# A change to a kernel

A Trainium2 kernel in raw Bass. Each change is traced through the code before it is run; then its result is given, and at the end why.

## The inputs

From the reference program:

~~~python
kernel_name = 'mk_seq_postln_d1_jaxref_r8_20e676'
_drawn_inputs = setup_inputs
def setup_inputs(seed: int=0):
    np.random.seed(seed)
    _w = jnp.asarray
    def _L0_attn_setup():
        import jax, jax.numpy as jnp
        import numpy as np
        N_HEAD = 32
        ROPE_BASE = 10000.0
        def _rope_cos_sin(T, n_elem, dtype):
            theta = 1.0 / ROPE_BASE ** (jnp.arange(0, n_elem, 2, dtype=dtype) / n_elem)
            seq_idx = jnp.arange(T, dtype=dtype)
            idx_theta = jnp.outer(seq_idx, theta)
            idx_theta2 = jnp.concatenate([idx_theta, idx_theta], axis=-1)
            return (jnp.cos(idx_theta2), jnp.sin(idx_theta2))
        def _apply_rope(x, cos, sin):
            d2 = x.shape[-1] // 2
            rot = jnp.concatenate([-x[..., d2:], x[..., :d2]], axis=-1)
            return x * cos + rot * sin
        key = jax.random.key(seed)
        k1, k2, k3, k4 = jax.random.split(key, 4)
        B, T, C = (1, 256, 512)
        s_in = 1.0 / np.sqrt(C)
        return {'x': jax.random.normal(k1, (B, T, C), jnp.float32), 'w_attn': jax.random.normal(k2, (3 * C, C), jnp.float32) * s_in, 'w_proj': jax.random.normal(k3, (C, C), jnp.float32) * s_in, 'adapter_wte': jax.random.normal(k4, (10, C), jnp.float32), 'gating': jnp.ones((1,), jnp.float32)}
    _L0_attn_in = _L0_attn_setup()
    def _L0_ffn_setup():
        import jax, jax.numpy as jnp
        import numpy as np
        TOP_K = 2
        SCALING = 32.0 / 64.0
        key = jax.random.key(seed)
        ks = jax.random.split(key, 6)
        Bsz, S, Din, Dout, R, E = (4, 256, 512, 512, 64, 16)
        x = jax.random.normal(ks[0], (Bsz, S, Din), dtype=jnp.float32)
        base_w = jax.random.normal(ks[1], (Dout, Din), dtype=jnp.float32) * 0.02
        base_b = jax.random.normal(ks[2], (Dout,), dtype=jnp.float32) * 0.02
        A = jax.random.normal(ks[3], (R, Din), dtype=jnp.float32) * (1.0 / np.sqrt(Din))
        B = jax.random.normal(ks[4], (E, Dout, R), dtype=jnp.float32) * 0.02
        router_w = jax.random.normal(ks[5], (E, Din), dtype=jnp.float32) * 0.02
        return {'x': x, 'base_w': base_w, 'base_b': base_b, 'A': A, 'B': B, 'router_w': router_w}
    _L0_ffn_in = _L0_ffn_setup()
    _d = {'L0_attn_x': _L0_attn_in['x'], 'L0_attn_w_attn': _L0_attn_in['w_attn'], 'L0_attn_w_proj': _L0_attn_in['w_proj'], 'L0_attn_adapter_wte': _L0_attn_in['adapter_wte'], 'L0_attn_gating': _L0_attn_in['gating'], 'L0_ffn_base_w': _L0_ffn_in['base_w'], 'L0_ffn_base_b': _L0_ffn_in['base_b'], 'L0_ffn_A': _L0_ffn_in['A'], 'L0_ffn_B': _L0_ffn_in['B'], 'L0_ffn_router_w': _L0_ffn_in['router_w']}
    _x0 = _d['L0_attn_x']
    _d['L0_attn_x'] = jax.random.normal(jax.random.fold_in(jax.random.key(seed), 1), (2, 1024, 512), dtype=_x0.dtype)
    del _x0
    return _d
def setup_inputs(seed=0):
    import zlib
    import numpy as np
    out = dict(_drawn_inputs(seed))
    spreads = {}
    factors = {'L0_ffn_base_b': 3.179}
    for name, (base, spread) in spreads.items():
        noise = np.random.default_rng([zlib.crc32(name.encode()), seed]).standard_normal(out[name].shape)
        drawn = base * np.exp(spread * noise) if base else spread * noise
        out[name] = jnp.asarray(drawn.astype(out[name].dtype))
    for name, factor in factors.items():
        out[name] = (out[name] * factor).astype(out[name].dtype)
    return out
~~~

## The kernel

This version passes the check below. Parts that the changes do not touch are left out, as marked.

~~~python
from contextlib import ExitStack
import concourse.bass as bass
from concourse import mybir
F32 = mybir.dt.float32
F32R = mybir.dt.float32r
I32 = mybir.dt.int32
ALU = mybir.AluOpType
ACT = mybir.ActivationFunctionType
AX = mybir.AxisListType
NB, T, C, H = 2, 1024, 512, 32
HD = C // H
J = 10
E, R = 16, 64
P = 128
CC = C // P
TT = 512
NTT = T // TT
BANK = 512
HG = 4
GB = H // HG
G = NB * GB
QT = T // P
PARTS = 2
TERMS = [(0, 0), (1, 0), (0, 1)]
KR = len(TERMS) * HD
KX = KR + 2
HALF = P // 2
NEG = -3.0e38
VW = 32
# ... lines 30 to 32 left out
HEAD = {"y_added": 2, "unit_full": 4, "unit_read": 8, "roped": 2, "part_low": 2,
        "value_read": 2, "adapter_shifted": 2, "x_high": 2, "x_low": 2, "pst0": 16, "pst1": 16}
# ... lines 35 to 45 left out
NMB = len(MAX_BANKS)
NMX = HG * NMB
LEAD = 8
ROWS_LAG = 2
NORM_LAG = 3
NORM = [(0, 4), (4, 4)]
STEPS = [(0, 0), (0, 3), (0, 1), (0, 2)] + [(1, kb) for kb in (0, 7, 1, 6, 2, 5, 3, 4)]
NS = len(STEPS)
LAST_STEP = [max(n for n in range(NS) if STEPS[n][0] == hf) for hf in range(2)]
SCORE_BANKS = HG * NS
SCORE_BUFS, MAX_BUFS, PT_BUFS = 3, 4, 6
DIAGONAL = [n for n in range(NS) if STEPS[n][1] // 4 == STEPS[n][0]]
def queries(st):
    hf, kb = STEPS[st]
# ... lines 60 to 62 left out
def max_of(w):
    pr, r = divmod(w, 2 * NMB)
# ... lines 65 to 82 left out
SLOTS = NMX + 3
def place_slots():
    first, norm_at, calc_at, rows_at, slot, tiles = [], [], None, None, 0, 0
    for c in range(SCORE_BANKS):
# ... lines 87 to 90 left out
        for _ in range(PAIRS_AT.count(c)):
# ... lines 92 to 96 left out
            slot, tiles = slot + 2, tiles + 2
    assert slot == SLOTS and tiles == NMX
    return first + [SLOTS], norm_at, calc_at, rows_at
FIRST, NORM_AT, CALC_AT, ROWS_AT = place_slots()
# ... lines 101 to 104 left out
    if slot in NORM_AT:
# ... lines 106 to 112 left out
def use_of(g, slot):
    return USE0[g] + sum(held(g, n) for n in range(slot))
def norm_use(g, i):
    if i == 0:
        return use_of(g, NORM_AT[1])
    return use_of(g + 1, NORM_AT[0]) if g + 1 < G else USE0[G]
NORM_USES = [norm_use(_g, i) for _g in range(G) for i in range(len(NORM))]
# ... lines 120 to 126 stand in the diff
Y_BANK, PROJ_BANK, X_BANK, ROUTER_BANK, FF_BANK = 3, 4, 5, 2, (7, 6)
CW = [("w_projT", 0), ("base_wT", 0), ("B_T", 0), ("B_T", CC)]
def runs(pick):
    out, r = [], 0
    while r < len(TERMS):
# ... lines 132 to 134 left out
        out.append((r, n, TERMS[r][pick]))
        r += n
    return out
LOADS = 2 * (len(runs(0)) + len(runs(1)))
SOFT_ORDER = [(0, 0), (1, 0), (0, 1), (2, 0), (1, 1), (3, 0), (2, 1), (3, 1)]
SOFT_STEPS = (1, 4)
# ... lines 141 to 146 stand in the diff
    with eng.Fori(0, NTC // 2 - 3) as i:
        for k in range(2):
# ... lines 149 to 151 left out
def build(nc, d):
    with ExitStack() as ctx:
        def sem(name):
            return ctx.enter_context(nc.semaphore(name))
        def psum(name, cols, dt=F32):
            return ctx.enter_context(nc.psum_tensor(name, [P, cols], dt))
        def sb(stack, name, shape, dt=F32):
            return stack.enter_context(nc.sbuf_tensor(name, shape, dt))
        q_parts = nc.dram_tensor("q_parts", (NB * H, PARTS, HD, T), F32, kind="Internal").ap()
        k_parts = nc.dram_tensor("k_parts", (NB * H, PARTS, HD, T), F32, kind="Internal").ap()
        ident = sb(ctx, "ident", [P, P])
        ones = sb(ctx, "ones", [4 * QT, P], F32R)
# ... lines 164 to 166 left out
        mneg = sb(ctx, "mneg", [P, 2, 2, 2 * QT], F32R)
# ... lines 168 to 170 left out
        with ExitStack() as a:
# ... lines 172 to 174 left out
            xh, xl = [None, None], [None, None]
# ... lines 176 to 183 stand in the diff
            gate = sb(a, "gate", [P, 1])
# ... lines 185 to 189 left out
            with ExitStack() as a0:
                at_raw = sb(a0, "at_raw", [P, CC, J])
                ath = sb(a0, "ath", [P, CC, 80], F32R)
                atl = sb(a0, "atl", [P, CC, 80], F32R)
# ... lines 194 to 208 left out
        qs, ks = [None] * 3, [None] * 3
# ... lines 210 to 212 left out
        vb = [sb(bc, f"vb{i}", [P, QT, HG, VW]) for i in range(3)]
        yts = sb(bc, "yts", [P, T])
        rden = sb(bc, "rden", [P, QT, HG])
        ynew = sb(bc, "ynew", [P, QT, HG, HD])
        yrow = [sb(bc, f"yrow{i}", [P, BANK]) for i in range(len(NORM))]
        def rows_of(buf, i, dt=F32R):
# ... lines 219 to 231 stand in the diff
            wbl = sb(c, "wbl", [P, 8, C], F32R)
            xth = [sb(c, f"xth{i}", [P, CC, P], F32R) for i in range(2)]
            xtl = [sb(c, f"xtl{i}", [P, CC, P], F32R) for i in range(2)]
            bias = sb(c, "bias", [P, C])
# ... lines 236 to 238 left out
        def half(i, dt=None):
            return bank[i // 2][:, 512 * (i % 2):512 * (i % 2) + 512]
# ... lines 241 to 252 left out
        def S(name):
            if name not in s:
                s[name] = sem(name)
            return s[name]
        def three(pe, out, lh, ll, rh, rl, first, last):
            pe.matmul(out, lh, rh, start=first, stop=False)
            pe.matmul(out, ll, rh, start=False, stop=False)
            return pe.matmul(out, lh, rl, start=False, stop=last)
        NU = 4
        NV = 12
        TILES = NB * NTT
# ... lines 264 to 267 left out
        wst = [v_flat[:, i * CC * C:(i + 1) * CC * C].rearrange("p (c n) -> p c n", c=CC) for i in range(4)]
        WEIGHTS = [(wph[:], wpl[:]), (wfh, wfl), (wbh0, wbl[:, 0:CC]), (wbh1, wbl[:, CC:])]
# ... lines 270 to 283 stand in the diff
            sp.nop().then_inc(S("pst1"), HEAD["pst1"])
            def load_w(i):
                cs_, n0 = W_PIECES[i]
                sp.dma_start(w_raw[:, cs_, n0:n0 + C], wT_d[:, cs_, n0:n0 + C]).then_inc(S(f"w{i}_ld"), 16)
# ... lines 288 to 301 left out
            def load_x(b, u, tau, hf):
                sp.wait_ge(S("x_high"), HEAD["x_high"] + 2 * tau + hf)
                sp.wait_ge(S("x_low"), HEAD["x_low"] + 2 * tau + hf)
                sp.dma_start(xs[:], xT_d[:, 2 * hf:2 * hf + 2, b * T + u * TT:b * T + (u + 1) * TT]).then_inc(S("x_ld"), 16)
            def store_unit(b, u, tau, j):
                n = 4 * tau + j
                dst = (q_parts if j < 2 else k_parts)[bass.ds(b * H + (j % 2) * 16, 16)]
                sp.wait_ge(S("part_low"), HEAD["part_low"] + n + 1)
                for r in range(PARTS):
                    for hf in range(2):
                        sp.dma_start(dst[:, r, 8 * hf:8 * hf + 8, u * TT:(u + 1) * TT],
                                     part[j % 2][:, r, hf, :].bitcast(F32)).then_inc(S(f"pst{j % 2}"), 16)
# ... lines 314 to 332 stand in the diff
                    tau = NTT * b + u
                    more = tau + 1 < TILES
# ... lines 335 to 350 stand in the diff
                name, k0 = CW[n]
                sp.dma_start(wst[n], d[name].rearrange("(c p) n -> p c n", p=P)[:, k0:k0 + CC]).then_inc(S(f"cw{n}_ld"), 16)
            def sp_group(g):
                if g + 2 < G:
                    load_group(g + 2)
                if g == SPLIT_GROUP - 1:
                    sp.wait_ge(S("v_built"), GB)
# ... lines 358 to 393 left out
        def _(gp):
# ... lines 395 to 399 left out
                gp.tensor_tensor(part[j % 2][:, 1], rope[j % 2][:], part[j % 2][:, 0], ALU.subtract).then_inc(S("part_low"), 1)
            def normalise(g, i):
                q0, nq = NORM[i]
                k = len(NORM) * g + i
                src = yrow[i][:, 0:nq * P].rearrange("p (q h e) -> p q h e", q=nq, h=HG)
# ... lines 405 to 412 left out
            def build_v(g):
                if g >= 3:
                    gp.wait_ge(S("pv_done"), NS * (g - 2))
                gp.wait_ge(S("v_set"), 6)
                gp.tensor_copy(vb[g % 3][:, :, :, 0:HD], v_all[:, g].rearrange("p q (h e) -> p q h e", e=HD)
# ... lines 418 to 431 stand in the diff
                gp.wait_ge(S("y_added"), HEAD["y_added"] + len(NORM) * GB)
                gp.tensor_copy(ytile[t].rearrange("p (g n) -> p g n", g=GB), y_all[:, 0:GB, t, :]).then_inc(S("y_tile"), 1)
            def split_proj(c_):
                gp.wait_ge(S("cw0_ld"), 16)
                gp.tensor_copy(wph[:, c_], wst[0][:, c_]).then_inc(S("wp_high"), 1)
                gp.wait_ge(S("wp_high"), c_ + 1)
                gp.tensor_tensor(wpl[:, c_], wst[0][:, c_], wph[:, c_], ALU.subtract).then_inc(S("wp_low"), 1)
# ... lines 439 to 481 left out
            drive_tiles(gp, gp_c)
        @block.scalar
        def _(act):
            act.nop().then_inc(S("value_read"), HEAD["value_read"])
            act.nop().then_inc(S("x_high"), HEAD["x_high"])
# ... lines 487 to 499 stand in the diff
                act.wait_ge(S("roped"), HEAD["roped"] + n + 1)
                act.wait_ge(S(f"pst{j % 2}"), HEAD[f"pst{j % 2}"] + 16 * 4 * (2 * tau + j // 2))
                act.copy(part[j % 2][:, 0], rope[j % 2][:]).then_inc(S("part_high"), 1)
            def evac(tau, w, out, src):
                act.wait_ge(S("value_full"), NV * tau + w + 1)
                act.copy(out, src).then_inc(S("value_read"), 1)
# ... lines 506 to 518 left out
            for b in range(NB):
                for u in range(NTT):
                    tau = NTT * b + u
                    def v_out(a_):
                        return v_all[:, bass.ds(b * GB, GB), u * 4 + a_, :]
                    def y_out(a_):
# ... lines 525 to 561 stand in the diff
                act.wait_ge(S("pv_done"), NS * g + LAST_STEP[i] + 1)
                if g > 0:
                    act.wait_ge(S("max_full"), norm_use(g - 1, i) + 1)
                act.copy(yts[:, i * BANK:(i + 1) * BANK], values_out).then_inc(S("y_copied"), 1)
            def copy_out(g, i):
                act.wait_ge(S("max_full"), norm_use(g, i) + 1)
# ... lines 568 to 570 left out
            def act_group(g):
                for c in range(SCORE_BANKS):
                    st, h = divmod(c, HG)
                    if c in norm_chunk(g):
                        back, i = NORM_OF[norm_chunk(g).index(c)]
                        if g + back >= 0:
                            copy_out(g + back, i)
                    n, k = g * SCORE_BANKS + c, NS * g + st
                    if c == copy_at(g)[0]:
# ... lines 580 to 586 stand in the diff
                        act.wait_ge(S("pv_done"), k - PT_BUFS + 1)
                    act.wait_ge(S("score_full"), n + 1)
                    act.activation(pt[k % PT_BUFS][:, h, 0:width(st)], half(n % SCORE_BUFS)[:, 0:width(st)],
                                   ACT.Exp, scale=float(HD) ** -0.5).then_inc(S("exp_done"), 1)
            def high_b(n):
                act.wait_ge(S(f"cw{n}_ld"), 16)
                act.wait_ge(S("score_full"), G * SCORE_BANKS)
# ... lines 594 to 598 left out
            def tile_y(t, m):
                if ahead(t - 1):
                    act.wait_ge(S("y_transposed"), t - 1)
                bb, qt = t >> 3, t & 7
# ... lines 603 to 644 left out
        def _(ve):
            ve.nop().then_inc(S("unit_read"), HEAD["unit_read"])
            ve.nop().then_inc(S("roped"), HEAD["roped"])
            ve.nop().then_inc(S("adapter_shifted"), HEAD["adapter_shifted"])
            ve.nop().then_inc(S("x_low"), HEAD["x_low"])
# ... lines 650 to 657 stand in the diff
                                 xh[m][:, 2 * hf:2 * hf + 2], ALU.subtract).then_inc(S("x_low"), 1)
            x_low(0, 0, 0)
            w_low(0)
            x_low(0, 0, 1)
            w_low(1)
# ... lines 663 to 726 left out
            def max_bank(g, w, use):
                pr, par, pieces = max_of(w)
                h = 2 * par + pr
                ve.wait_ge(S("max_full"), use + 1)
                src, m = max_out(use), g % 3
                col, last = 0, None
                for qt, k0, nk in pieces:
                    blk = src[:, col:col + nk * P]
                    if k0 + nk == qt + 1:
                        last = ve.tensor_tensor_reduce(blk, blk, cmask[:, BANK - nk * P:], 1.0, NEG, ALU.add, ALU.max,
                                                       mx[m][:, 0, h, qt:qt + 1])
                    else:
                        last = ve.tensor_reduce(mx[m][:, 1, h, qt:qt + 1], blk, AX.X, ALU.max)
                    col += nk * P
                last.then_inc(S("max_read"), 1)
            def max_rows(g, use):
                ve.wait_ge(S("max_read"), reads_before(use))
                ve.tensor_reduce(mall[:], mx[g % 3][:].rearrange("p s h q -> p (h q) s"), AX.X, ALU.max
                                 ).then_inc(S("max_joined"), 1)
                ve.wait_ge(S("max_joined"), g + 1)
                rows = mall[:].rearrange("p (a n) -> p a n", a=2)
                ve.tensor_scalar(mneg[:, :, 0], rows, -1.0, None, ALU.mult).then_inc(S("max_neg_high"), 1)
                ve.wait_ge(S("max_neg_high"), g + 1)
                ve.scalar_tensor_tensor(out=mneg[:, :, 1], in0=rows, scalar=-1.0, in1=mneg[:, :, 0],
                                        op0=ALU.mult, op1=ALU.subtract).then_inc(S("max_negated"), 1)
            def copy_rows(g, use):
                ve.wait_ge(S("max_full"), use + 1)
                ve.tensor_copy(mrow[g % 3][:], max_out(use)[0:2 * HG * QT, 0:P]
                               ).then_inc(S("max_read"), 1)
            ve.wait_ge(S("mask_ld"), 16)
            ve.wait_ge(S("max_cleared"), 4)
            for b in range(NB):
                for u in range(NTT):
                    tau = NTT * b + u
                    rotate(tau, u, 0)
# ... lines 762 to 783 stand in the diff
                k = len(NORM) * g + i
# ... lines 785 to 787 left out
                src = yrow[i][:, 0:nq * P].rearrange("p (q h e) -> p q h e", q=nq, h=HG)
# ... lines 789 to 976 left out
        def _(pe):
# ... lines 978 to 995 stand in the diff
                o = j * 256 + hf * P
                for c_ in range(CC):
# ... lines 998 to 1006 stand in the diff
                return last
# ... lines 1008 to 1020 stand in the diff
                pe.wait_ge(S("roped"), HEAD["roped"] + 4 * tau + 2)
# ... lines 1022 to 1029 stand in the diff
                                         akbd[:, hg, hf].rearrange("p h j -> p (h j)"), start=(hf == 0), stop=(hf == 1))
                last.then_inc(S("adapter_scores"), 1)
            def a_trans(tau, a_, w):
                out = v_use(tau, w)
                pe.wait_ge(S("adapter_step"), SOFT_TILE * tau + soft_before(a_, 1) + SOFT_STEPS[1])
                src = pa[a_][:].rearrange("p h j -> p (h j)")
                for i in range(4):
                    last = pe.transpose(out[0:80, i * P:(i + 1) * P], src[:, 80 * i:80 * i + 80], ident[:])
                last.then_inc(S("value_full"), 1)
            def a_out(tau, a_, w):
                out = v_use(tau, w)
                pe.wait_ge(S("value_read"), HEAD["value_read"] + NV * tau + w - 1)
                for i in range(4):
                    last = pe.matmul(out[:, i * P:(i + 1) * P], pat[a_ % 2][:, i], avbd[:, i], start=True, stop=True)
                last.then_inc(S("value_full"), 1)
            def free_bank(use):
                if use >= USE0[G - 1]:
                    pe.wait_ge(S("max_read"), reads_before(MAX_TOTAL))
                    pe.wait_ge(S("out_copied"), NORM_USES.index(use))
                elif use < NMX + 1:
                    if use >= 2:
                        pe.wait_ge(S("max_read"), use - 1)
                elif use <= NMX + MAX_BUFS:
                    pe.wait_ge(S("max_read"), NMX - 1 if (use % MAX_BUFS) != 3 else NMX + 1)
                elif use - MAX_BUFS in NORM_USES:
                    pe.wait_ge(S("out_copied"), NORM_USES.index(use - MAX_BUFS) + 1)
                else:
                    pe.wait_ge(S("max_read"), reads_before(use - MAX_BUFS) + 1)
                return max_out(use)
            def score(g, c):
                st, h = divmod(c, HG)
                (_, kb), (q0, q1) = STEPS[st], queries(st)
# ... lines 1062 to 1138 stand in the diff
                out = free_bank(norm_use(g, i))
                for q in range(nq):
                    last = pe.transpose(out[:, q * P:(q + 1) * P], yts[:, (q0 + q) * P:(q0 + q + 1) * P], ident[:])
                last.then_inc(S("max_full"), 1)
            def weighted(g, st):
# ... lines 1144 to 1150 left out
                if st in DIAGONAL:
                    pe.wait_ge(S("diag_masked"), 8 * g + DIAGONAL.index(st) + 1)
                else:
                    pe.wait_ge(S("exp_done"), g * SCORE_BANKS + HG * (st + 1))
                src = pt[(NS * g + st) % PT_BUFS]
                for h in range(HG):
                    last = pe.matmul(values_out[VW * h:VW * h + VW, q0 - hf * BANK:], vb[g % 3][:, kb, h, :],
# ... lines 1158 to 1165 stand in the diff
                            back, i = NORM_OF[NORM_AT.index(slot)]
                            trans_out(g + back, i)
                        elif slot == ROWS_AT:
# ... lines 1169 to 1175 stand in the diff
                    if g == G - 1:
                        first_tiles(c)
                    score(g, c)
                    if g > 0 and c + SCORE_BANKS in values_at(g - 1):
# ... lines 1180 to 1192 stand in the diff
                    pe.wait_ge(S("max_read"), reads_before(MAX_TOTAL))
                    pe.wait_ge(S("out_copied"), len(NORM) * (G - 1) - 1)
                if ahead(t):
                    pe.wait_ge(S("y_low"), t)
                for c_ in range(CC):
# ... lines 1198 to 1312 left out
    qk = w[:2 * C].reshape(2, 2, 16, 2, 8, C).transpose(0, 1, 3, 2, 4, 5).reshape(2 * C, C)
# ... lines 1314 to 1333 left out
~~~

## The check

Each version is built for the chip and then run in the instruction-level simulator with its race detector on. The run must end, and the outputs must be finite and agree with the reference within bounds. A version can fail by a data race, a semaphore race, a deadlock, NaN or inf, wrong values, a read of memory that it has not written, or a refusal by the build. The simulator fills memory that was never written with NaN and refuses most reads of bytes that still belong to an earlier tile.

## Change 1, to the kernel above

~~~diff
--- before.py
+++ after.py
@@ -120,7 +120,11 @@
 def reads_before(use):
     return use - sum(n < use for n in NORM_USES)
 NTC = NB * QT
-EARLY = (16, 26)
+EARLY = (14, 20)
+EARLY_AT = [[(1, 1), (1, 3), (2, 1), (2, 2), (3, 0), (3, 1), (3, 3)], [(1, 1), (1, 2), (1, 3)]]
+LATE_AT = [(2, 1), (2, 3), (3, 1), (3, 3)]
+LEAD_FIRST = 2
+LEAD_CHUNKS = [2, 4]
 Y_AT = [0, 7]
 PROJ_AT = [(6, 12, 19, 20), (25, 29, 33, 35)]
 SPLIT_GROUP = G - 4
@@ -141,6 +145,8 @@
 SOFT_TILE = 4 * sum(SOFT_STEPS)
 def soft_before(a_, part_):
     return sum(SOFT_STEPS[p_] for _, p_ in SOFT_ORDER[:SOFT_ORDER.index((a_, part_))])
+def first_slots(c):
+    return min(FIRST[c], max(0, 2 * ((c - LEAD_CHUNKS[-1] - 2) // 2)))
 def drive_tiles(eng, step):
     for j in range(4):
         step(j, j % 2)
@@ -176,8 +182,10 @@
             for i in range(2):
                 xh[i] = sb(a, f"xh{i}", [P, CC, TT], F32R)
                 xl[i] = sb(a, f"xl{i}", [P, CC, TT], F32R)
-            wh = sb(a, "wh", [P, CC, 3 * C], F32R)
-            wl = sb(a, "wl", [P, CC, 3 * C], F32R)
+            wqh = sb(a, "wqh", [P, CC, 2 * C], F32R)
+            wql = sb(a, "wql", [P, CC, 2 * C], F32R)
+            wvh = sb(a, "wvh", [P, CC, C], F32R)
+            wvl = sb(a, "wvl", [P, CC, C], F32R)
             xs = sb(a, "xs", [P, 2, TT])
             part = [sb(a, f"part{i}", [P, PARTS, 2, TT], F32R) for i in range(2)]
             pat = [sb(a, f"pat{i}", [80, 4, P]) for i in range(2)]
@@ -219,13 +227,13 @@
             dims = "p a t" if len(buf.shape) == 3 else "p a b c"
             flat = buf[:].rearrange(f"{dims} -> p ({dims[2:]})")
             return (flat if flat.dtype == dt else flat.bitcast(dt))[:, i * C:(i + 1) * C]
-        yth, ytl = ([rows_of(qs[1], 2 * n + i).rearrange("p (c n) -> p c n", c=CC) for i in range(2)] for n in range(2))
-        gth, gtl = (ks[1][:, i].rearrange("p (c n) -> p c n", c=8) for i in range(2))
+        yth, ytl = ([rows_of(qs[2], 2 * n + i).rearrange("p (c n) -> p c n", c=CC) for i in range(2)] for n in range(2))
+        gth, gtl = (ks[2][:, i].rearrange("p (c n) -> p c n", c=8) for i in range(2))
         ytile, xin = ([rows_of(buf, i, F32) for i in range(2)] for buf in (vb[1], vb[2]))
         ar_raw = cmask[:, 0:CC * (R + E)].rearrange("p (c n) -> p c n", c=CC)
         x1, xb = ([v_all[:].rearrange("p g q n -> p (g q n)")[:, (2 * n + i) * C:(2 * n + i + 1) * C] for i in range(2)] for n in range(2))
         wfh, wfl, wbh0, wbh1 = (buf[:].rearrange("p r t -> p (r t)").rearrange("p (c n) -> p c n", c=CC)
-                                for buf in (qs[2], ks[2], qs[0], ks[0]))
+                                for buf in (qs[1], ks[1], qs[0], ks[0]))
         with ExitStack() as b:
             pt = [sb(b, f"pt{i}", [P, HG, BANK]) for i in range(PT_BUFS)]
         with ExitStack() as c:
@@ -270,14 +278,18 @@
         w_raw = y_flat[:, 0:CC * 3 * C].rearrange("p (c n) -> p c n", c=CC)
         x_raw = y_flat[:, CC * 3 * C:CC * 3 * C + 2 * TT].rearrange("p (c n) -> p c n", c=2)
         W_PIECES = [(slice(0, 2), 0), (slice(2, 4), 0), (slice(0, 4), C), (slice(0, 4), 2 * C)]
-        def issue_group(eng, g):
-            for dst, src, pick in ((qs[g % 3], q_parts, 0), (ks[g % 3], k_parts, 1)):
+        W_PARTS = [tuple((wv if n0 == 2 * C else wq)[:, cs_, n0 % (2 * C):n0 % (2 * C) + C] for wq, wv in ((wqh, wvh), (wql, wvl)))
+                   for cs_, n0 in W_PIECES]
+        def slot_of(g):
+            return 2 * g % 3
+        def issue_group(eng, g, slot, done):
+            for dst, src, pick in ((qs[slot], q_parts, 0), (ks[slot], k_parts, 1)):
                 heads = src[g * HG:(g + 1) * HG].rearrange("(r a) s d t -> a s d r t", a=2)
                 for r, n, p0 in runs(pick):
                     for par in range(2):
                         r0 = HALF * par + HD * r
                         eng.dma_start(dst[r0:r0 + HD * n].bitcast(F32),
-                                      heads[par, p0:p0 + n].rearrange("s d r t -> (s d) r t")).then_inc(S(f"qk{g % 3}"), 16)
+                                      heads[par, p0:p0 + n].rearrange("s d r t -> (s d) r t")).then_inc(S(done), 16)
         @block.sync
         def _(sp):
             sp.nop().then_inc(S("pst0"), HEAD["pst0"])
@@ -314,19 +326,19 @@
             def load_group(g):
                 if g >= 3:
                     sp.wait_ge(S("score_full"), SCORE_BANKS * (g - 2))
-                issue_group(sp, g)
-            def load_ones():
+                issue_group(sp, g, slot_of(g), f"qk{g % 3}")
+            def load_ones(slots, done):
                 sp.wait_ge(S("ones_set"), 1)
-                for i in range(3):
+                for i in slots:
                     for par in range(2):
                         r0 = HALF * par
                         sp.dma_start(ks[i][r0 + KR:r0 + KX].rearrange("s r (q t) -> s (r q) t", t=P).bitcast(F32),
-                                     ones[:].bitcast(F32)).then_inc(S("ones_ld"), 16)
+                                     ones[:].bitcast(F32)).then_inc(S(done), 16)
             def store_max(g, use):
                 sp.wait_ge(S("max_read"), reads_before(use) + 1)
                 for par in range(2):
                     r0 = HALF * par
-                    sp.dma_start(qs[g % 3][r0 + KR:r0 + KX].rearrange("s r (q t) -> s (r q) t", t=P).bitcast(F32),
+                    sp.dma_start(qs[slot_of(g)][r0 + KR:r0 + KX].rearrange("s r (q t) -> s (r q) t", t=P).bitcast(F32),
                                  mrow[g % 3][4 * QT * par:4 * QT * (par + 1)].bitcast(F32)).then_inc(S(f"mrow{g % 3}"), 16)
             for b in range(NB):
                 for u in range(NTT):
@@ -335,16 +347,27 @@
                     if more:
                         load_x(*divmod(tau + 1, NTT), tau + 1, 0)
                     store_unit(b, u, tau, 0)
-                    if more:
+                    if tau + 2 < TILES:
                         load_x(*divmod(tau + 1, NTT), tau + 1, 1)
                     store_unit(b, u, tau, 1)
+                    if tau + 2 == TILES:
+                        load_x(*divmod(tau + 1, NTT), tau + 1, 1)
+                    if not more:
+                        sp.wait_ge(S("unit_full"), HEAD["unit_full"] + NU * TILES)
+                        load_group(1)
                     store_unit(b, u, tau, 2)
-                    if not more:
-                        sp.wait_ge(S("value_full"), NV * TILES)
-                        load_group(1)
-                        load_ones()
-                        store_max(0, NMX)
+                    if tau == TILES - 3:
+                        sp.wait_ge(S("pst0"), HEAD["pst0"] + 16 * 4 * NTT * 2)
+                        sp.wait_ge(S("unit_full"), HEAD["unit_full"] + NU * (tau + 1))
+                        issue_group(sp, 0, 1, "qk_early")
+                    if tau == TILES - 2:
+                        sp.wait_ge(S("unit_full"), HEAD["unit_full"] + NU * (tau + 1))
+                        load_group(0)
+                        load_ones([slot_of(0)], "ones0_ld")
                     store_unit(b, u, tau, 3)
+            store_max(0, NMX)
+            sp.wait_ge(S("value_full"), NV * TILES)
+            load_ones([slot_of(1), slot_of(2)], "ones_ld")
             for n in range(2):
                 sp.wait_ge(S(f"pst{n}"), HEAD[f"pst{n}"] + 16 * 4 * TILES * 2)
             def load_weight(n):
@@ -418,14 +441,13 @@
                                ).then_inc(S("v_built"), 1)
             for tau in range(TILES):
                 for j in range(NU):
-                    if tau == TILES - 1 and j == NU - 1:
-                        gp.wait_ge(S("value_full"), NV * TILES)
-                        gp.wait_ge(S("value_read"), HEAD["value_read"] + NV * (TILES - 1))
-                        for i in range(3):
-                            gp.memset(vb[i][:, :, :, HD:HD + 1], 1.0).then_inc(S("v_set"), 1)
-                            gp.memset(vb[i][:, :, :, HD + 1:VW], 0.0).then_inc(S("v_set"), 1)
-                        build_v(0)
                     remainder(tau, j)
+            gp.wait_ge(S("unit_full"), HEAD["unit_full"] + NU * TILES)
+            gp.wait_ge(S("value_read"), HEAD["value_read"] + NV * (TILES - 1))
+            for i in range(3):
+                gp.memset(vb[i][:, :, :, HD:HD + 1], 1.0).then_inc(S("v_set"), 1)
+                gp.memset(vb[i][:, :, :, HD + 1:VW], 0.0).then_inc(S("v_set"), 1)
+            build_v(0)
             gp.wait_ge(S("part_low"), HEAD["part_low"] + 4 * TILES)
             def tile_y(t):
                 gp.wait_ge(S("pv_done"), (G - 2) * NS)
@@ -487,13 +509,15 @@
             def w_high(i):
                 cs_, n0 = W_PIECES[i]
                 act.wait_ge(S(f"w{i}_ld"), 16)
-                act.copy(wh[:, cs_, n0:n0 + C], w_raw[:, cs_, n0:n0 + C]).then_inc(S("w_high"), 1)
+                act.copy(W_PARTS[i][0], w_raw[:, cs_, n0:n0 + C]).then_inc(S("w_high"), 1)
             def x_high(tau, m, hf):
                 if tau == 0:
                     act.wait_ge(S(("x_ld", "x_first")[hf]), 16)
                 else:
                     act.wait_ge(S("x_ld"), 16 * (2 * tau + hf))
                     act.wait_ge(S("unit_full"), HEAD["unit_full"] + NU * (tau - 1))
+                if tau == TILES - 1:
+                    act.wait_ge(S("max_full"), EARLY[0])
                 act.copy(xh[m][:, 2 * hf:2 * hf + 2], x_raw if tau == 0 and hf == 1 else xs[:]).then_inc(S("x_high"), 1)
             def first(tau, j):
                 n = 4 * tau + j
@@ -525,37 +549,42 @@
                         return y_all[:, bass.ds(b * GB, GB), u * 4 + a_, :]
                     def vb_(w):
                         return half(4 + w % 2)
+                    def to_groups(w, out):
+                        evac(tau, w, out, vb_(w).rearrange("p (g n) -> p g n", g=GB))
+                    def to_pat(w):
+                        evac(tau, w, pat[w % 2][:], vb_(w)[0:80].rearrange("p (g n) -> p g n", g=4))
+                    end = tau == TILES - 1
                     first(tau, 0)
-                    if tau + 1 < TILES:
+                    if tau + 2 < TILES:
                         x_high(tau + 1, 1 - u, 0)
-                    evac(tau, 0, v_out(0), vb_(0).rearrange("p (g n) -> p g n", g=GB))
-                    evac(tau, 1, v_out(1), vb_(1).rearrange("p (g n) -> p g n", g=GB))
+                    to_groups(0, v_out(0))
+                    to_groups(1, v_out(1))
                     first(tau, 1)
-                    evac(tau, 2, v_out(2), vb_(2).rearrange("p (g n) -> p g n", g=GB))
-                    evac(tau, 3, v_out(3), vb_(3).rearrange("p (g n) -> p g n", g=GB))
+                    if not end:
+                        to_groups(2, v_out(2))
+                        to_groups(3, v_out(3))
+                    if tau + 2 == TILES:
+                        x_high(tau + 1, 1 - u, 0)
                     for a_ in range(4):
                         exp_a(tau, a_)
-                    evac(tau, 4, pat[0][:], vb_(4)[0:80].rearrange("p (g n) -> p g n", g=4))
-                    evac(tau, 5, pat[1][:], vb_(5)[0:80].rearrange("p (g n) -> p g n", g=4))
-                    if tau + 1 < TILES:
+                    if end:
+                        first(tau, 2)
+                        to_groups(2, v_out(2))
+                        first(tau, 3)
+                        to_groups(3, v_out(3))
+                    to_pat(4)
+                    to_pat(5)
+                    if not end:
                         x_high(tau + 1, 1 - u, 1)
-                    evac(tau, 6, y_out(0), vb_(6).rearrange("p (g n) -> p g n", g=GB))
-                    evac(tau, 7, y_out(1), vb_(7).rearrange("p (g n) -> p g n", g=GB))
-                    evac(tau, 8, pat[0][:], vb_(8)[0:80].rearrange("p (g n) -> p g n", g=4))
-                    evac(tau, 9, pat[1][:], vb_(9)[0:80].rearrange("p (g n) -> p g n", g=4))
-                    first(tau, 2)
-                    if tau == TILES - 1:
-                        evac(tau, 10, y_out(2), vb_(10).rearrange("p (g n) -> p g n", g=GB))
-                        evac(tau, 11, y_out(3), vb_(11).rearrange("p (g n) -> p g n", g=GB))
+                    to_groups(6, y_out(0))
+                    to_groups(7, y_out(1))
+                    to_pat(8)
+                    to_pat(9)
+                    if not end:
+                        first(tau, 2)
                         first(tau, 3)
-                    else:
-                        first(tau, 3)
-                        evac(tau, 10, y_out(2), vb_(10).rearrange("p (g n) -> p g n", g=GB))
-                        evac(tau, 11, y_out(3), vb_(11).rearrange("p (g n) -> p g n", g=GB))
-                    if tau == TILES - 2:
-                        for n in range(2):
-                            act.wait_ge(S(f"pst{n}"), HEAD[f"pst{n}"] + 16 * 4 * NTT * 2)
-                        issue_group(act, 0)
+                    to_groups(10, y_out(2))
+                    to_groups(11, y_out(3))
             act.wait_ge(S("part_high"), 4 * TILES)
             act.wait_ge(S("value_full"), NV * TILES)
             def evac_y(g, i):
@@ -580,7 +609,7 @@
                         evac_y(g, 0)
                     if c == COPY_AT[1] - SCORE_BANKS and g > 0:
                         evac_y(g - 1, 1)
-                    if c == 2 * HG and g == 0:
+                    if c == HG and g == 0:
                         for i in range(2):
                             act.wait_ge(S(f"pst{i}"), HEAD[f"pst{i}"] + 16 * 4 * TILES * 2)
                     if h == 0 and k >= PT_BUFS:
@@ -650,8 +679,7 @@
             def w_low(i):
                 cs_, n0 = W_PIECES[i]
                 ve.wait_ge(S("w_high"), i + 1)
-                ve.tensor_tensor(wl[:, cs_, n0:n0 + C], w_raw[:, cs_, n0:n0 + C], wh[:, cs_, n0:n0 + C],
-                                 ALU.subtract).then_inc(S("w_low"), 1)
+                ve.tensor_tensor(W_PARTS[i][1], w_raw[:, cs_, n0:n0 + C], W_PARTS[i][0], ALU.subtract).then_inc(S("w_low"), 1)
             def x_low(tau, m, hf):
                 ve.wait_ge(S("x_high"), HEAD["x_high"] + 2 * tau + hf + 1)
                 ve.tensor_tensor(xl[m][:, 2 * hf:2 * hf + 2], x_raw if tau == 0 and hf == 1 else xs[:],
@@ -762,22 +790,24 @@
                     rotate(tau, u, 1)
                     if tau == 0:
                         spread_adapter()
-                    if tau == TILES - 1:
+                    if tau + 2 == TILES:
                         for w in range(EARLY[0]):
                             max_bank(0, w, w)
                     if tau + 1 < TILES:
                         x_low(tau + 1, 1 - u, 0)
+                    else:
+                        for w in range(*EARLY):
+                            max_bank(0, w, w)
                     for a_, part_ in SOFT_ORDER:
                         (soft_shift, soft_scale)[part_](tau, a_)
                     if tau + 1 < TILES:
                         x_low(tau + 1, 1 - u, 1)
                     rotate(tau, u, 2)
-                    if tau + 1 == TILES:
-                        for w in range(EARLY[0], NMX):
-                            max_bank(0, w, w)
-                        max_rows(0, NMX)
-                        copy_rows(0, NMX)
                     rotate(tau, u, 3)
+            for w in range(EARLY[1], NMX):
+                max_bank(0, w, w)
+            max_rows(0, NMX)
+            copy_rows(0, NMX)
             ve.wait_ge(S("roped"), HEAD["roped"] + 4 * TILES)
             def invert(g, i):
                 q0, nq = NORM[i]
@@ -978,18 +1008,18 @@
             pe.nop().then_inc(S("unit_full"), HEAD["unit_full"])
             def adapter():
                 pe.wait_ge(S("adapter_low"), 1)
-                for i, (w0, bk) in enumerate(((1, 6), (2, 7))):
-                    pe.wait_ge(S("w_low"), w0 + 2)
+                for i, (piece, bk) in enumerate(((2, 6), (3, 7))):
+                    pe.wait_ge(S("w_low"), piece + 1)
+                    high, low = W_PARTS[piece]
                     for c_ in range(CC):
-                        last = three(pe, half(bk)[0:80], ath[:, c_], atl[:, c_], wh[:, c_, w0 * C:(w0 + 1) * C],
-                                     wl[:, c_, w0 * C:(w0 + 1) * C], c_ == 0, c_ == CC - 1)
+                        last = three(pe, half(bk)[0:80], ath[:, c_], atl[:, c_], high[:, c_], low[:, c_], c_ == 0, c_ == CC - 1)
                     last.then_inc(S(("adapter_k_full", "adapter_v_full")[i]), 1)
             def adapter_transposes():
                 pe.wait_ge(S("adapter_k_copied"), 1)
                 for i in range(4):
                     last = pe.transpose(half(6)[:, 80 * i:80 * i + 80], pat[0][:, i], ident[0:80, 0:80])
                 last.then_inc(S("adapter_k_transposed"), 1)
-            def unit_half(tau, m, j, hf, between=None):
+            def unit_half(tau, m, j, hf):
                 n = 4 * tau + j
                 if hf == 0:
                     pe.wait_ge(S("unit_read"), HEAD["unit_read"] + 4 * (n - 1))
@@ -998,9 +1028,7 @@
                     if n == 0 and hf == 0 and c_ % 2 == 0:
                         pe.wait_ge(S("x_low"), HEAD["x_low"] + c_ // 2 + 1)
                         pe.wait_ge(S("w_low"), c_ // 2 + 1)
-                    if c_ == 2 and between:
-                        between()
-                    last = three(pe, half(2 * (j % 2) + hf), wh[:, c_, o:o + P], wl[:, c_, o:o + P],
+                    last = three(pe, half(2 * (j % 2) + hf), wqh[:, c_, o:o + P], wql[:, c_, o:o + P],
                                  xh[m][:, c_], xl[m][:, c_], c_ == 0, c_ == CC - 1)
                 if hf == 1:
                     last.then_inc(S("unit_full"), 1)
@@ -1008,13 +1036,15 @@
             def v_use(tau, w):
                 pe.wait_ge(S("value_read"), HEAD["value_read"] + NV * tau + w - 1)
                 return half(4 + w % 2)
-            def values(tau, m, a_, between=None):
+            def values(tau, m, a_):
                 out = v_use(tau, a_)
                 for c_ in range(CC):
-                    if c_ == 2 and between:
-                        between()
+                    if tau + 2 >= TILES and (a_, c_) in EARLY_AT[tau + 2 - TILES]:
+                        early_max()
+                    if tau + 1 == TILES and (a_, c_) in LATE_AT:
+                        early_max()
                     last = three(pe, out, xh[m][:, c_, a_ * P:(a_ + 1) * P], xl[m][:, c_, a_ * P:(a_ + 1) * P],
-                                 wh[:, c_, 2 * C:3 * C], wl[:, c_, 2 * C:3 * C], c_ == 0, c_ == CC - 1)
+                                 wvh[:, c_], wvl[:, c_], c_ == 0, c_ == CC - 1)
                 last.then_inc(S("value_full"), 1)
             def a_scores(tau, a_):
                 m = 4 * tau + a_
@@ -1022,8 +1052,8 @@
                 pe.wait_ge(S("adapter_shifted"), HEAD["adapter_shifted"] + m - 1)
                 if m == 0:
                     pe.wait_ge(S("adapter_k_spread"), 4)
-                if tau == TILES - 1 and a_ < 2:
-                    pe.wait_ge(S("max_read"), EARLY[0])
+                if tau + 2 >= TILES and a_ < 2:
+                    pe.wait_ge(S("max_read"), EARLY[tau + 2 - TILES])
                 for hg in range(2):
                     for hf in range(2):
                         last = pe.matmul(half(6 + a_ % 2)[:, hg * 160:hg * 160 + 160], rope[hg][:, hf, a_ * P:(a_ + 1) * P],
@@ -1062,77 +1092,101 @@
                 if c == 0:
                     pe.wait_ge(S(f"mrow{g % 3}"), 32 * (g // 3 + 1))
                 if g == 0 and c == 0:
-                    pe.wait_ge(S("ones_ld"), 16 * 6)
+                    pe.wait_ge(S("ones0_ld"), 16 * 2)
+                if g == 1 and c == 0:
+                    pe.wait_ge(S("ones_ld"), 16 * 4)
                 n = g * SCORE_BANKS + c
                 if n >= SCORE_BUFS:
                     pe.wait_ge(S("exp_done"), n + 1 - SCORE_BUFS)
                 r0 = HALF * (h % 2)
-                pe.matmul(half(n % SCORE_BUFS)[:, 0:q1 - q0], ks[g % 3][r0:r0 + KX, h // 2, kb * P:(kb + 1) * P],
-                          qs[g % 3][r0:r0 + KX, h // 2, q0:q1], start=True, stop=True).then_inc(S("score_full"), 1)
-            def max_scores(g, w, use):
+                pe.matmul(half(n % SCORE_BUFS)[:, 0:q1 - q0], ks[slot_of(g)][r0:r0 + KX, h // 2, kb * P:(kb + 1) * P],
+                          qs[slot_of(g)][r0:r0 + KX, h // 2, q0:q1], start=True, stop=True).then_inc(S("score_full"), 1)
+            def max_scores(g, w, use, slot):
                 pr, par, pieces = max_of(w)
                 r0 = HALF * par
+                out, col = free_bank(use), 0
+                for qt, k0, nk in pieces:
+                    last = pe.matmul(out[:, col:col + nk * P], qs[slot][r0:r0 + KR, pr, qt * P:(qt + 1) * P],
+                                     ks[slot][r0:r0 + KR, pr, k0 * P:(k0 + nk) * P], start=True, stop=True)
+                    col += nk * P
+                last.then_inc(S("max_full"), 1)
+            def group_max(g, w, use):
                 if w == 0:
                     pe.wait_ge(S(f"qk{g % 3}"), 16 * LOADS * (g // 3 + 1))
-                out, col = free_bank(use), 0
-                for qt, k0, nk in pieces:
-                    last = pe.matmul(out[:, col:col + nk * P], qs[g % 3][r0:r0 + KR, pr, qt * P:(qt + 1) * P],
-                                     ks[g % 3][r0:r0 + KR, pr, k0 * P:(k0 + nk) * P], start=True, stop=True)
-                    col += nk * P
-                last.then_inc(S("max_full"), 1)
+                max_scores(g, w, use, slot_of(g))
+            def trans_rows(g, use):
+                pe.wait_ge(S("max_negated"), g + 1)
+                pe.transpose(free_bank(use)[0:2 * HG * QT, 0:P], mneg[:].rearrange("p a s n -> p (a s n)").bitcast(F32),
+                             ident[:]).then_inc(S("max_full"), 1)
             early = [0]
-            def early_max(last_of):
-                for _ in range(2):
-                    w = early[0]
-                    if w < last_of:
-                        if EARLY[0] <= w < EARLY[0] + 2:
-                            pe.wait_ge(S("adapter_shifted"), HEAD["adapter_shifted"] + 4 * TILES - 1 + w % 2)
-                        max_scores(0, w, w)
-                        early[0] = w + 1
+            def early_max():
+                w = early[0]
+                if w == 0:
+                    pe.wait_ge(S("qk_early"), 16 * LOADS)
+                if w == EARLY[0]:
+                    pe.wait_ge(S("qk0"), 16 * LOADS)
+                for n in range(2):
+                    if w in (0, *EARLY):
+                        before = 4 * (TILES - 2 + (0, *EARLY).index(w)) - 1 + n
+                        pe.wait_ge(S("adapter_shifted"), HEAD["adapter_shifted"] + before)
+                    max_scores(0, w + n, w + n, 1 if w < EARLY[0] else slot_of(0))
+                early[0] = w + 2
             for b in range(NB):
                 for u in range(NTT):
                     tau = NTT * b + u
-                    end = tau == TILES - 1
-                    def first_part():
-                        if end:
-                            early_max(EARLY[0])
-                    def second_part():
-                        if end:
-                            early_max(EARLY[1])
                     pe.wait_ge(S("x_low"), HEAD["x_low"] + (2 * (tau + 1) if tau else 1))
                     for j in range(2):
                         unit_half(tau, u, j, 0)
                         unit_half(tau, u, j, 1)
                     if tau == 0:
                         adapter()
-                    for a_ in range(4):
-                        values(tau, u, a_, first_part)
-                        first_part()
-                        if tau == 0 and a_ == 1:
-                            adapter_transposes()
-                    for a_ in range(3):
-                        a_scores(tau, a_)
-                    unit_half(tau, u, 2, 0)
-                    a_scores(tau, 3)
-                    unit_half(tau, u, 2, 1)
-                    a_trans(tau, 0, 4)
-                    a_trans(tau, 1, 5)
-                    unit_half(tau, u, 3, 0, second_part)
-                    a_out(tau, 0, 6)
-                    second_part()
-                    a_out(tau, 1, 7)
-                    a_trans(tau, 2, 8)
-                    a_trans(tau, 3, 9)
-                    second_part()
-                    unit_half(tau, u, 3, 1, second_part)
-                    a_out(tau, 2, 10)
-                    second_part()
-                    a_out(tau, 3, 11)
-            pe.wait_ge(S("value_full"), NV * TILES)
-            def trans_rows(g, use):
-                pe.wait_ge(S("max_negated"), g + 1)
-                pe.transpose(free_bank(use)[0:2 * HG * QT, 0:P], mneg[:].rearrange("p a s n -> p (a s n)").bitcast(F32),
-                             ident[:]).then_inc(S("max_full"), 1)
+                    if tau < TILES - 1:
+                        for a_ in range(4):
+                            values(tau, u, a_)
+                            if tau == 0 and a_ == 1:
+                                adapter_transposes()
+                        for a_ in range(3):
+                            a_scores(tau, a_)
+                        unit_half(tau, u, 2, 0)
+                        a_scores(tau, 3)
+                        unit_half(tau, u, 2, 1)
+                        a_trans(tau, 0, 4)
+                        a_trans(tau, 1, 5)
+                        unit_half(tau, u, 3, 0)
+                        a_out(tau, 0, 6)
+                        a_out(tau, 1, 7)
+                        a_trans(tau, 2, 8)
+                        a_trans(tau, 3, 9)
+                        unit_half(tau, u, 3, 1)
+                        a_out(tau, 2, 10)
+                        a_out(tau, 3, 11)
+                    else:
+                        values(tau, u, 0)
+                        values(tau, u, 1)
+                        a_scores(tau, 0)
+                        a_scores(tau, 1)
+                        unit_half(tau, u, 2, 0)
+                        a_scores(tau, 2)
+                        a_scores(tau, 3)
+                        unit_half(tau, u, 2, 1)
+                        unit_half(tau, u, 3, 0)
+                        unit_half(tau, u, 3, 1)
+                        values(tau, u, 2)
+                        values(tau, u, 3)
+                        a_trans(tau, 0, 4)
+                        a_trans(tau, 1, 5)
+                        early_max()
+                        a_out(tau, 0, 6)
+                        a_out(tau, 1, 7)
+                        early_max()
+                        a_trans(tau, 2, 8)
+                        a_trans(tau, 3, 9)
+                        early_max()
+                        a_out(tau, 2, 10)
+                        a_out(tau, 3, 11)
+            while early[0] < NMX:
+                early_max()
+            trans_rows(0, NMX)
             def trans_out(g, i):
                 q0, nq = NORM[i]
                 pe.wait_ge(S("y_copied"), 2 * g + 1 + i)
@@ -1158,8 +1212,13 @@
                                      src[:, h, 0:q1 - q0], start=(kb == 0), stop=(st == LAST_STEP[hf]))
                 last.then_inc(S("pv_done"), 1)
             def pe_group(g):
+                slots = FIRST if g else [first_slots(c) for c in range(SCORE_BANKS)] + [SLOTS]
                 for c in range(SCORE_BANKS):
-                    for slot in range(FIRST[c], FIRST[c + 1]):
+                    if g == 0 and c in LEAD_CHUNKS:
+                        for w in range(2):
+                            w += 2 * (LEAD_FIRST + LEAD_CHUNKS.index(c))
+                            group_max(1, w, NMX + 1 + w)
+                    for slot in range(slots[c], slots[c + 1]):
                         if not held(g, slot) or g == G - 1:
                             continue
                         if slot in NORM_AT:
@@ -1169,7 +1228,7 @@
                             trans_rows(g + 1, use_of(g, slot))
                         else:
                             n, w = max_tile(slot)
-                            max_scores(g + n, w, use_of(g, slot))
+                            group_max(g + n, w, use_of(g, slot))
                     if g == G - 1 and c in norm_chunk(g):
                         back, i = NORM_OF[norm_chunk(g).index(c)]
                         trans_out(g + back, i)
@@ -1180,13 +1239,10 @@
                         weighted(g - 1, values_at(g - 1).index(c + SCORE_BANKS))
                     if c in values_at(g):
                         weighted(g, values_at(g).index(c))
-            for w in range(EARLY[1], NMX):
-                max_scores(0, w, w)
-            trans_rows(0, NMX)
             pe.wait_ge(S("unit_read"), HEAD["unit_read"] + 4 * NU * TILES)
             pe.wait_ge(S("value_read"), HEAD["value_read"] + NV * TILES)
-            for w in range(LEAD):
-                max_scores(1, w, NMX + 1 + w)
+            for w in range(2 * LEAD_FIRST):
+                group_max(1, w, NMX + 1 + w)
             def t_y(t, m):
                 pe.wait_ge(S("y_tile"), t + 1)
                 if isinstance(t, int) and t == 0:
~~~

### Trace

1. The hunks in order.
- `EARLY` becomes (14, 20). `EARLY_AT`, `LATE_AT`, `LEAD_FIRST`, `LEAD_CHUNKS` and `first_slots` are new.
- `wh`/`wl` split into `wqh`/`wql` (16384 B each) and `wvh`/`wvl` (8192 B each).
- The tail aliases swap `qs[1]`/`ks[1]` with `qs[2]`/`ks[2]`.
- `W_PARTS` and `slot_of(g) = 2*g % 3` are new; `issue_group` takes a slot and a semaphore.
- Sync: `load_ones` by slot, an early load into slot 1 (`qk_early`), group 0 into slot 0, group 1 before its units are all stored, and new places for `store_max` and the ones.
- GpSimd: the `vb` memsets and `build_v(0)` move after the last remainder and wait on `unit_full`.
- Scalar: `x_high` waits `max_full`, tile 3 is reordered, and the `pst` wait moves to `c == HG`.
- Vector: maxima in three parts.
- Tensor: new names, early maxima inside `values`, tile 3 reordered, lead tiles split.

2. Weight pieces. `n0 % (2*C)` gives columns 0, 0, 512 of `wqh` and 0 of `wvh`. Units read `o = j*256 + hf*P`, at most 896..1023, inside 1024. `adapter()` waits `w_low` 3 and 4 for pieces 2 and 3 before units j=2,3 and `values` use them. Total bytes are unchanged: 2*24576 = 2*16384 + 2*8192.

3. Is the DRAM source of the early load complete? At tau=1, after store j=2, the wait is 16 + 16*4*2*2 = 272. Stores j=0,2 for tau 0 and 1 are 4 units of 4 DMAs, 256 in all, plus the head of 16: every one is needed for 272. Group 0 is heads 0..3 of batch 0, all written under `pst0`, both halves of T. Group 1, heads 4..7, is covered by the same wait.

4. Is slot 1's SBUF free? Allocation lines 172-174 and 210-212 are left out. Sizes: each x buffer is 8192 B, each `qs`/`ks` 8192 B. The natural map is slot 0 = `xh[0],xl[0]`, slot 1 = `xh[1],xl[1]`, slot 2 = `wqh`, `vb` in `wql`. Exact offsets cannot be confirmed; the old times of loading (slot 0 after tile 2, slot 1 after all values) agree with it.
Under it, tau=1 uses m=1. Its last reader is `unit_half(...,3,1)`, and the wait is `unit_full` 4+8 = 12. The overwrite by `x_high(3, 1, ·)` waits `max_full >= 14`. Tile 2 has 7 entries of two maxima, numbers 0..13, all reading slot 1. `x_low` follows `x_high`. Ordered both ways.

5. Slot 0 for group 0: at tau=2 sync waits `unit_full` 4+12. Tile 2 uses m=0 and its last unit is after its values, so `xh[0]`/`xl[0]` are dead. `early_max` at w=14 waits `qk0 >= 128`; `LOADS` is 2*(2+2) = 8, so 128 is the full load. Ones of slot 0 go to rows KR..KX, disjoint from the load's rows, and `score` waits `ones0_ld` 32 = 2 DMAs.

6. Slot 2 for group 1 while values(3,2..3) still run? Sync waits `unit_full` 20; only `wvh`/`wvl` are read after that. GpSimd's `vb` memsets wait the same 20. Three `vb` of 4096 B lie at relative 49152..61440, inside `wql` at 49152..65536. `build_v(0)` reads batch 0 values, and `value_read` 2+36 covers tiles 0..2.

7. Slot 1 again: `load_group(2)` has no `score_full` wait. Sync has already passed `value_full` 48 before `load_ones([2, 1])`, hence values(3,3) is finished. `ones_ld` 64 is 4 DMAs, waited at g=1. For g>=3, `slot_of(g) == slot_of(g-3)`, which its `score_full` wait covers. Tail: groups 13, 14, 15 sit in slots 2, 1, 0, formerly 1, 2, 0; the alias swap follows exactly.

8. PSUM banks 6 and 7, shared by adapter scores and early maxima. At w=0, `before` is 7 and 8, the shifts of m=6 and m=7. At w=14 it is 11 and 12, at w=20 it is 15 and 16. Conversely `a_scores` a_=0,1 waits `max_read` 14 in tile 2 and 20 in tile 3. Between maxima, `free_bank` waits `max_read` use-1. The mapping of `max_out` is not printed, but this two-buffer wait and the parity agree.

9. Deadlock in tile 2? Scalar does evac 0..3, then `x_high(3,·,0)`, needing 14 maxima. Tensor issues these in values up to (3,3). Vector reads them before `x_low(3,·,0)` and the softmax. `x_ld` for it is 96 = 6 loads, issued at the head of tau=2. `load_x(3,1)` waits the first half's `x_high` and `x_low`, neither of which needs it; sync's preceding stores need only parts 0 and 1. No cycle.

10. Tile 3. Vector: rotate 0,1, maxima 14..19, softmax, rotate 2,3, maxima 20 on. Tensor: values 0,1 with three pairs, scores 0,1, unit 2 first half, scores 2,3, the rest of units 2 and 3, then values(2). At (2,3), w=22 needs `max_read` 21, so Vector must pass rotate 3; both units are already issued. Rotations 2,3 need the softmax, whose exps Scalar runs before `first(3,2)` and evac 2. Scalar then does first 2, evac 2, first 3, evac 3: `roped` does not depend on evac 2. `first(3,3)` needs the store of unit 1, issued before sync's `unit_full` 20 wait. Unit 15 needs `unit_read` for 14 units only. The chain ends.

11. Value banks 4/5: Scalar keeps evac order 0..11 and Tensor issues 0..11 in that order. `a_out(...,6)` waits `value_read` 2+36+5, so pat[0] (use 4) is written. `to_pat(8)` comes after `value_full` 45, past a_out 6. Good.

12. After the tiles. `early` reaches 14+6+8+6 = 34, and the `while` completes `NMX` (36 fits; `MAX_BANKS` is left out). `trans_rows(0)` waits `max_negated`, implying all reads. Lead uses 37..40, then 41,42 at c=2 and 43,44 at c=4. `first_slots` stays 0 until c=8, so slots start in chunk 7, after all eight leads. Use numbers stay ascending.

13. Could the delayed slots of group 0 stall Scalar's `copy_out(0,0)`? Slot s is issued at latest near chunk s+7. Scalar in chunk c lets Tensor reach the slots of c+3. `FIRST`, `NORM_AT` and `norm_chunk` are not printed; with 39 slots in 48 chunks the delay near slot 17 is about 2 chunks, within the slack. Not closed exactly.

14. Scalar's `pst` wait at `c == HG` is earlier than before, hence stricter for `pt[1]`; `pt[0]` still begins after `value_full` 48. The stores it needs were all issued before `store_max(0, NMX)`, so it cannot block.

15. Weighing: every printed reuse has its wait, and no cycle appears. The riskiest access is the early load into slot 1 over tile 1's x buffers, closed by `unit_full` 12 before and `max_full >= 14` after. The residual risk is the unprinted allocation order and the chunk slack of step 13. The forecast is a pass.

Verdict before the run: it passes the check (chance of passing: 77 in 100).

### Result

The version passed the check. It also gave the right result on a Trainium2 chip.

## Why change 1 passed

A near version failed with a data race:

~~~text
RaceCondition: Single-core race (core 0)
WRITE(pt1) without proper synchronization with prior op READ(part0) that updates pst0 to 480, but this WRITE only waited on pst0 >= 464. The prior op is SDMA packets on HWDGE queue of SP (qSPDynamicHW) engines 0,1,2,3,4,5,6,7,8,9,10,11,12,13,14,15 (#102 on engine 0).
Prior Instruction I-188 :  SP DMACopy wait:S[part_low]>=17 out=[dt.float32@k_parts_set+1049088:[[32768, 16], [1024, 8], [1, 512]]] in=[dt.float32@part0_set:[[2048, 128], [1, 1], [1, 512]]] queue=qSPDynamicHW mode=Copy oob_is_err=True cce_op=AluOpType.bypass single_packet=False ant_dge_precooked=False  update:S[pst0]+=16
[cut]
~~~

From that version to this one:

~~~diff
--- before.py
+++ after.py
@@ -610,5 +610,5 @@
                     if c == COPY_AT[1] - SCORE_BANKS and g > 0:
                         evac_y(g - 1, 1)
-                    if c == 2 * HG and g == 0:
+                    if c == HG and g == 0:
                         for i in range(2):
                             act.wait_ge(S(f"pst{i}"), HEAD[f"pst{i}"] + 16 * 4 * TILES * 2)
~~~

The riskiest reuse is Scalar's exp output over the store buffers. With `PT_BUFS` 6, `pt[1]` is first written at st=1, c=4, which is `HG`. The message shows that `pt1` overlaps `part0`. Its reader waits `part_low` 17 = 2+14+1, so it is unit 14 (tile 3, j=2). `pst0` before that unit is 16+64*7 = 464, so its first store brings 480. Scalar had waited only 464, in `first(3,2)`.

The line `if c == HG and g == 0:` now waits `pst0` and `pst1` for 16+64*8 = 528 before `pt[1]` is touched. At `2 * HG` the wait came after all four writes at st=1.

The old kernel also had `2 * HG`. There sync issued `load_group(1)` after `store_unit(b, u, tau, 2)`, and Tensor waited `qk1` in its lead tiles before the first score. Likely that was the protection: the Trainium skill's page on DMA says that within one queue of one engine, a later descriptor's completion means earlier ones have finished reading. Change 1 issues `load_group(1)` before that store, so `qk1` no longer covers it.

The deciding rule, from the message, is that the write must be ordered after the store's read, which the store's own increments on `pst0` show.

The trace in hindsight. The forecast was right. Step 14 held the decisive line: it named `pt[1]` and the wait at `c == HG`. It did not see why the earlier wait was needed, namely that `load_group(1)` now precedes the store of unit 14, and it treated the move as merely "stricter".

Step 1 is false in "group 1 before its units are all stored": group 1 is heads 4..7 of batch 0, stored in tiles 0 and 1, as step 3 says. What `load_group(1)` now precedes is the store of tile 3's units 2 and 3.

Step 6 is false in "only `wvh`/`wvl` are read after that": `values(3,2)` and `values(3,3)` also read `xh[1]` and `xl[1]`. Step 7's `value_full` 48 covers those.

Steps 4 and 6 rested on the unprinted buffer order, step 8 on the unprinted `max_out`, step 12 on the left-out `MAX_BANKS`, and step 13 on a guess of "about 2 chunks". The pass settles that no check failed through these, but confirms no offset or chunk number.

To carry over. When a change moves a DMA load ahead of a store on the same queue, check whether a wait on that load was what showed the store's source had been read, and whether an explicit wait on the store's semaphore now precedes the first write over that source.
